# Expert block: ring depth of the gathers and stores, and the hand-over of the transposed hidden tile between PE, ScalarE and VectorE

A Trainium2 kernel in raw Bass, reviewed for correctness before it was run.

## The reference

~~~python
import numpy as np
import jax
import jax.numpy as jnp
def _softmax(x, axis=-1):
    return jax.nn.softmax(x, axis=axis)
def _gelu(x):
    return jax.nn.gelu(x, approximate=True)
def _silu(x):
    return jax.nn.silu(x)
def _sigmoid(x):
    return jax.nn.sigmoid(x)
def _layernorm(x, axis=-1, eps=1e-05):
    m = jnp.mean(x, axis=axis, keepdims=True)
    v = jnp.var(x, axis=axis, keepdims=True)
    return (x - m) / jnp.sqrt(v + eps)
def _scatter_add(tgt, idx, src, axis=0):
    return tgt.at[idx].add(src)
def _segment_sum(src, seg, n):
    return jax.ops.segment_sum(src, seg, n)
kernel_name = 'mk_recurrent_d1_jaxref_r4_35f635'
def setup_inputs(seed: int=0):
    np.random.seed(seed)
    _w = jnp.asarray
    def _L0_attn_setup():
        import jax, jax.numpy as jnp
        import numpy as np
        DIM = 256
        HID = int(DIM * 1.5)
        GHID = int(DIM * 2)
        K = 4
        ALPHA_LOG_SCALE = -8.0
        def _rmsnorm(x, gamma):
            n = jnp.linalg.norm(x, axis=-1, keepdims=True)
            return gamma * jnp.sqrt(jnp.asarray(x.shape[-1], x.dtype)) * (x / n)
        def _causal_depthwise_conv(x, w, b):
            xc = jnp.transpose(x, (0, 2, 1))
            xc = jnp.pad(xc, ((0, 0), (0, 0), (K - 1, 0)))
            y = jax.lax.conv_general_dilated(xc, w, window_strides=(1,), padding='VALID', dimension_numbers=('NCH', 'OIH', 'NCH'), feature_group_count=w.shape[0])
            y = y + b[None, :, None]
            return jnp.transpose(y, (0, 2, 1))
        def _linear_scan(alpha, x):
            def combine(c1, c2):
                a1, b1 = c1
                a2, b2 = c2
                return (a1 * a2, a2 * b1 + b2)
            _, h = jax.lax.associative_scan(combine, (alpha, x), axis=1)
            return h
        key = jax.random.key(seed)
        ks = jax.random.split(key, 8)
        N, T = (4, 512)
        x = jax.random.normal(ks[0], (N, T, DIM), jnp.float32)
        W_in = jax.random.normal(ks[1], (2 * HID, DIM), jnp.float32) * DIM ** (-0.5)
        conv_w = jax.random.normal(ks[2], (HID, 1, K), jnp.float32) * 0.25
        conv_b = jnp.zeros((HID,), jnp.float32)
        W_gates = jax.random.normal(ks[3], (2 * HID, HID), jnp.float32) * HID ** (-0.5)
        b_gates = jnp.zeros((2 * HID,), jnp.float32)
        forget_base = jnp.linspace(-4.323, -9.0, HID, dtype=jnp.float32)
        W_out = jax.random.normal(ks[4], (DIM, HID), jnp.float32) * HID ** (-0.5)
        W_grow = jax.random.normal(ks[5], (2 * GHID, DIM), jnp.float32) * DIM ** (-0.5)
        W_shrink = jax.random.normal(ks[6], (DIM, GHID), jnp.float32) * GHID ** (-0.5)
        gamma1 = jnp.ones((DIM,), jnp.float32)
        gamma2 = jnp.ones((DIM,), jnp.float32)
        return {'x': x, 'gamma1': gamma1, 'W_in': W_in, 'conv_w': conv_w, 'conv_b': conv_b, 'W_gates': W_gates, 'b_gates': b_gates, 'forget_base': forget_base, 'W_out': W_out, 'gamma2': gamma2, 'W_grow': W_grow, 'W_shrink': W_shrink}
    _L0_attn_in = _L0_attn_setup()
    def _L0_ffn_setup():
        import jax, jax.numpy as jnp
        import numpy as np
        B, T, D, E, H, K = (4, 512, 256, 8, 512, 2)
        key = jax.random.key(seed)
        k0, k1, k2, k3 = jax.random.split(key, 4)
        x = jax.random.normal(k0, (B, T, D), dtype=jnp.float32)
        router_w = jax.random.normal(k1, (E, D), dtype=jnp.float32) * D ** (-0.5)
        w1 = jax.random.normal(k2, (E, D, H), dtype=jnp.float32) * D ** (-0.5)
        w2 = jax.random.normal(k3, (E, H, D), dtype=jnp.float32) * H ** (-0.5)
        return {'x': x, 'router_w': router_w, 'w1': w1, 'w2': w2}
    _L0_ffn_in = _L0_ffn_setup()
    _d = {'L0_attn_x': _L0_attn_in['x'], 'L0_attn_gamma1': _L0_attn_in['gamma1'], 'L0_attn_W_in': _L0_attn_in['W_in'], 'L0_attn_conv_w': _L0_attn_in['conv_w'], 'L0_attn_conv_b': _L0_attn_in['conv_b'], 'L0_attn_W_gates': _L0_attn_in['W_gates'], 'L0_attn_b_gates': _L0_attn_in['b_gates'], 'L0_attn_forget_base': _L0_attn_in['forget_base'], 'L0_attn_W_out': _L0_attn_in['W_out'], 'L0_attn_gamma2': _L0_attn_in['gamma2'], 'L0_attn_W_grow': _L0_attn_in['W_grow'], 'L0_attn_W_shrink': _L0_attn_in['W_shrink'], 'L0_ffn_router_w': _L0_ffn_in['router_w'], 'L0_ffn_w1': _L0_ffn_in['w1'], 'L0_ffn_w2': _L0_ffn_in['w2']}
    _x0 = _d['L0_attn_x']
    _d['L0_attn_x'] = jax.random.normal(jax.random.fold_in(jax.random.key(seed), 1), (8, 1024, 256), dtype=_x0.dtype)
    del _x0
    return _d
def reference(L0_attn_x, L0_attn_gamma1, L0_attn_W_in, L0_attn_conv_w, L0_attn_conv_b, L0_attn_W_gates, L0_attn_b_gates, L0_attn_forget_base, L0_attn_W_out, L0_attn_gamma2, L0_attn_W_grow, L0_attn_W_shrink, L0_ffn_router_w, L0_ffn_w1, L0_ffn_w2):
    def _L0_attn_ref(x, gamma1, W_in, conv_w, conv_b, W_gates, b_gates, forget_base, W_out, gamma2, W_grow, W_shrink):
        import jax, jax.numpy as jnp
        import numpy as np
        DIM = 256
        HID = int(DIM * 1.5)
        GHID = int(DIM * 2)
        K = 4
        ALPHA_LOG_SCALE = -8.0
        def _rmsnorm(x, gamma):
            n = jnp.linalg.norm(x, axis=-1, keepdims=True)
            return gamma * jnp.sqrt(jnp.asarray(x.shape[-1], x.dtype)) * (x / n)
        def _causal_depthwise_conv(x, w, b):
            xc = jnp.transpose(x, (0, 2, 1))
            xc = jnp.pad(xc, ((0, 0), (0, 0), (K - 1, 0)))
            y = jax.lax.conv_general_dilated(xc, w, window_strides=(1,), padding='VALID', dimension_numbers=('NCH', 'OIH', 'NCH'), feature_group_count=w.shape[0])
            y = y + b[None, :, None]
            return jnp.transpose(y, (0, 2, 1))
        def _linear_scan(alpha, x):
            def combine(c1, c2):
                a1, b1 = c1
                a2, b2 = c2
                return (a1 * a2, a2 * b1 + b2)
            _, h = jax.lax.associative_scan(combine, (alpha, x), axis=1)
            return h
        xn = _rmsnorm(x, gamma1)
        u = jnp.einsum('btd,hd->bth', xn, W_in)
        gate, v = jnp.split(u, 2, axis=-1)
        v = _causal_depthwise_conv(v, conv_w, conv_b)
        g = jnp.einsum('bth,gh->btg', v, W_gates) + b_gates
        forget, inp = jnp.split(g, 2, axis=-1)
        log_alpha = ALPHA_LOG_SCALE * jax.nn.softplus(forget_base) * jax.nn.sigmoid(forget)
        alpha = jnp.exp(log_alpha)
        beta = jnp.sqrt(1.0 - alpha ** 2 + 1e-06)
        xg = beta * jax.nn.sigmoid(inp) * v
        h = _linear_scan(alpha, xg)
        hawk_out = jnp.einsum('bth,dh->btd', jax.nn.gelu(gate, approximate=False) * h, W_out)
        x = x + hawk_out
        xn2 = _rmsnorm(x, gamma2)
        grow = jnp.einsum('btd,gd->btg', xn2, W_grow)
        gate2, v2 = jnp.split(grow, 2, axis=-1)
        mlp = jnp.einsum('btg,dg->btd', jax.nn.gelu(gate2, approximate=False) * v2, W_shrink)
        return x + mlp
    def _L0_ffn_ref(x, router_w, w1, w2):
        import jax, jax.numpy as jnp
        import numpy as np
        B, T, D, E, H, K = (4, 512, 256, 8, 512, 2)
        Bb, Tt, Dd = x.shape
        N = Bb * Tt
        logits = jnp.einsum('btd,ed->bte', x, router_w)
        top_vals, top_idx = jax.lax.top_k(logits, K)
        top_w = jax.nn.softmax(top_vals, axis=-1)
        xf = x.reshape(N, Dd)
        h = jnp.einsum('nd,edh->enh', xf, w1)
        h = jnp.square(jax.nn.relu(h))
        y = jnp.einsum('enh,ehd->end', h, w2)
        idx_f = top_idx.reshape(N, K)
        w_f = top_w.reshape(N, K)
        y_sel = y[idx_f, jnp.arange(N)[:, None]]
        out = jnp.einsum('nk,nkd->nd', w_f, y_sel)
        return out.reshape(Bb, Tt, Dd)
    x = L0_attn_x
    xn = _layernorm(x, axis=-1)
    s = _L0_attn_ref(xn, L0_attn_gamma1, L0_attn_W_in, L0_attn_conv_w, L0_attn_conv_b, L0_attn_W_gates, L0_attn_b_gates, L0_attn_forget_base, L0_attn_W_out, L0_attn_gamma2, L0_attn_W_grow, L0_attn_W_shrink)
    g = _silu(_L0_ffn_ref(xn, L0_ffn_router_w, L0_ffn_w1, L0_ffn_w2))
    x = x + s * g
    return x
_drawn_inputs = setup_inputs
def setup_inputs(seed=0):
    import zlib
    import numpy as np
    out = dict(_drawn_inputs(seed))
    spreads = {'L0_attn_gamma1': (1.0, 0.2),
     'L0_attn_conv_b': (0.0, 0.1),
     'L0_attn_b_gates': (0.0, 0.535),
     'L0_attn_gamma2': (1.0, 0.2)}
    factors = {}
    for name, (base, spread) in spreads.items():
        noise = np.random.default_rng([zlib.crc32(name.encode()), seed]).standard_normal(out[name].shape)
        drawn = base * np.exp(spread * noise) if base else spread * noise
        out[name] = jnp.asarray(drawn.astype(out[name].dtype))
    for name, factor in factors.items():
        out[name] = (out[name] * factor).astype(out[name].dtype)
    return out
~~~

## The kernel before

This version passed the check below.

Parts that the change does not touch are left out, as marked.

~~~python
from contextlib import ExitStack
import concourse.bass as bass
from concourse import mybir
P = 128
F32 = mybir.dt.float32
F32R = mybir.dt.float32r
BF16 = mybir.dt.bfloat16
U32 = mybir.dt.uint32
I32 = mybir.dt.int32
ALU = mybir.AluOpType
ACT = mybir.ActivationFunctionType
AX_X = mybir.AxisListType.X
ds = bass.ds
LN_EPS = 1e-5
BETA_EPS = 1e-6
ALPHA_LOG_SCALE = -8.0
BIG = 3.0e38
GROUP = 4
class Chain:
    def __init__(self, eng, sem):
        self.eng, self.sem, self.n, self.base = eng, sem, 0, None
    def link(self, ins):
        ins.then_inc(self.sem, 1)
        self.n += 1
        self.eng.wait_ge(self.sem, self.n if self.base is None else self.base + self.n)
    def repeat(self, i, first, per_turn):
        self.base = (i - first) * per_turn
        self.mark = self.n
    def end_turn(self, turns, per_turn):
        assert self.n - self.mark == per_turn, (self.n - self.mark, per_turn)
        self.base = None
        self.n = self.mark + turns * per_turn
def normalise_and_route(nc, sb, t, x, router_w, w1, w2, xn_dram):
    N, D = x.shape
    E, _, H = w1.shape
    NT = N // P
    NG = NT // GROUP
    KD, KH = D // P, H // P
    GC = GROUP * P
    T = t["tiles"]
    WD = KD * H
# ... lines 42 to 45 left out
    with ExitStack() as ctx:
        def sem(name):
            return ctx.enter_context(nc.semaphore(name))
        def tile(name, shape, dt=F32):
            return ctx.enter_context(nc.sbuf_tensor(name, shape, dt))
# ... lines 51 to 115 left out
        xT_ps = ctx.enter_context(nc.psum_tensor("xT_ps", [P, 2, KD, GC], F32))
        lg_ps = ctx.enter_context(nc.psum_tensor("lg_ps", [P, 2, GC], F32))
        pf_ps = ctx.enter_context(nc.psum_tensor("pf_ps", [P, 2, NT * E], F32))
        ident = t["ident"]
        block = ctx.enter_context(nc.Block())
        TURNS = NG // 2
        @block.sync
        def _(sp):
            def group_of(view, g):
                return view[g] if isinstance(g, int) else view[ds(g, 1)].rearrange("o p q d -> (o p) q d")
            def expert_in(i):
                for src, dst, landed in ((w1_v, stage1, w1_in), (w2_v, stage2, w2_in)):
                    if not (isinstance(i, int) and i == 0):
                        sp.wait_ge(w_lo, 2 * i)
                    s = group_of(src, i)
# ... lines 131 to 151 left out
        def _(pool):
# ... lines 153 to 163 left out
            def split_low(i, first):
                for n, (stage, landed) in enumerate(((stage1, w1_in), (stage2, w2_in))):
                    pool.wait_ge(w_hi, 2 * i + n + 1)
                    at = ds(i * 2 * WD + n * WD, WD)
                    pool.tensor_tensor(t["w_lo"][:, at], stage[:], t["w_hi"][:, at].bitcast(F32),
                                       ALU.subtract).then_inc(w_lo, 1)
            with pool.Fori(0, E) as i:
                split_low(i, False)
        @block.scalar
        def _(act):
# ... lines 174 to 179 left out
            def turn(i, first, last):
                for j in range(2):
                    g = 2 * i + j
                    if not (last and j == 1):
                        deviations(g + 1, 1 - j, first and j == 0)
                    act.wait_ge(xT_psum, g + 1)
                    if not first:
                        act.wait_ge(lg_psum, g - 1)
                    for k in range(KD):
                        ev = act.activation(xT[:, j, k], xT_ps[:, j, k], ACT.Copy)
                    ev.then_inc(xT_ready, 1)
                    stage, landed = ((stage1, w1_in), (stage2, w2_in))[j]
                    act.wait_ge(landed, 16 * (i + 1))
                    act.activation(t["w_hi"][:, ds(i * 2 * WD + j * WD, WD)], stage[:], ACT.Copy).then_inc(w_hi, 1)
            act.wait_ge(pool_const, 1)
            deviations(0, 0, True)
# ... lines 196 to 202 left out
        def _(pe):
            pe.wait_ge(small_in, 16)
            pe.wait_ge(dve_const, 1)
            for k in range(KD):
                tr = pe.transpose(pf_ps[:, 0, k * E:(k + 1) * E], rrow[:, k * P:(k + 1) * P], ident[0:E, 0:E])
            tr.then_inc(rT_psum, 1)
            def transposes(g, j, first):
                pe.wait_ge(xn_ready, g + 1)
                if not first:
                    pe.wait_ge(xT_ready, g - 1)
                for k in range(KD):
                    for q in range(GROUP):
                        tr = pe.transpose(xT_ps[:, j, k, q * P:(q + 1) * P], xn[:, j, q, k * P:(k + 1) * P], ident[:])
                tr.then_inc(xT_psum, 1)
            def logits(g, j, copied):
                pe.wait_ge(xT_ready, g + 1)
# ... lines 219 to 242 left out
            def place(i, j, n, flags):
                pe.wait_ge(onehot_ready, 2 * i + j + 1)
                for c in range(2):
                    mm = pe.matmul(perm, ohb[:, j, c], oha[:, j, c].rearrange("p v a -> p (v a)"),
                                   start=flags[0] and c == 0, stop=flags[1] and c == 1)
                mm.then_inc(onehot_used, 1)
            place(0, 0, 0, (True, False))
# ... lines 250 to 256 left out
        def _(dve):
            ch = Chain(dve, dve_chain)
            dve.wait_ge(pool_const, 1)
            dve.tensor_scalar(ident[:], row_f[:], col_f[:], None, ALU.is_equal).then_inc(dve_const, 1)
            dve.tensor_scalar(tri[:], row_f[:], col_f[:], None, ALU.is_gt)
            def stats(g, i, j):
# ... lines 263 to 270 left out
            def finish(g, i, j, first):
# ... lines 272 to 278 left out
                for q in range(GROUP):
                    ins = dve.tensor_scalar(xn[:, j, q], xa[:, j, q], mv[:, j, q, 0:1], rstd[:, j, q:q + 1],
                                            ALU.subtract, ALU.mult)
                ins.then_inc(xn_ready, 1)
            def keep_logits(g, j):
# ... lines 284 to 316 left out
            for n in range(2):
                ch.link(dve.tensor_reduce(best[n][:], score[:], AX_X, ALU.max))
                ch.link(dve.tensor_tensor(wk[0][:], score[:], spread_e(best[n][:]), ALU.is_equal))
                ch.link(dve.scalar_tensor_tensor(wk[1][:], wk[0][:], float(E), spread_t(iota_e[:]), ALU.mult, ALU.subtract))
                ch.link(dve.tensor_reduce(ix[:], wk[1][:], AX_X, ALU.max))
                ch.link(dve.tensor_tensor(wk[2][:], wk[1][:], spread_e(ix[:]), ALU.is_equal))
# ... lines 323 to 327 left out
            dve.tensor_tensor(chosen[:], oh[0][:], oh[1][:], ALU.add).then_inc(chosen_ready, 1)
            dve.tensor_tensor(ix[:], best[1][:], best[0][:], ALU.subtract).then_inc(score_gap, 1)
            dve.wait_ge(prefix_psum, 1)
            ch.link(dve.tensor_copy(tot[:], pf_ps[:, 1].rearrange("p (t e) -> p e t", e=E)))
# ... lines 332 to 339 left out
            ch.link(dve.tensor_tensor_scan(end_e[:], tiles_e[:], zeros_nt[:, 0:E], 0.0, ALU.add, ALU.add))
            ch.link(dve.tensor_tensor(start_e[:], end_e[:], tiles_e[:], ALU.subtract))
            ch.link(dve.tensor_tensor(inc[:], inc[:], tot[:], ALU.subtract))
            ch.link(dve.scalar_tensor_tensor(tot[:], start_e[:].unsqueeze(2).to_broadcast([P, E, NT]), float(P),
                                             inc[:], ALU.mult, ALU.add))
# ... lines 345 to 369 left out
            dve.wait_ge(gap_exp, 1)
            ch.link(dve.tensor_scalar(den[:], dexp[:], 1.0, None, ALU.add))
            ch.link(dve.reciprocal(t["wts"][:, 0], den[:]))
            dve.tensor_tensor(t["wts"][:, 1], t["wts"][:, 0], dexp[:], ALU.mult)
            ch.link(dve.tensor_tensor(cmp_e[:], end_e[0:1].unsqueeze(1).to_broadcast([1, T, E]),
                                      iota_a[0:1].unsqueeze(2).to_broadcast([1, T, E]), ALU.is_le))
            ch.link(dve.tensor_reduce(texp_f[:], cmp_e[:], AX_X, ALU.add))
            dve.tensor_scalar(t["tile_expert"][:], texp_f[:], float(E - 1), float(2 * WD), ALU.min, ALU.mult)
            dve.wait_ge(onehot_used, NT)
            ch.link(dve.tensor_copy(tokf[:], lg_ps[:, 0, T:2 * T]))
            dve.scalar_tensor_tensor(t["token_of_slot"][:], tokf[:], float(P), lg_ps[:, 0, 0:T],
                                     ALU.mult, ALU.add).then_inc(routed, 1)
            dve.wait_ge(routed, 1)
def experts(nc, t, xn_dram, y_dram, raw_loads):
    T = t["tiles"]
    D = xn_dram.shape[1]
    KD = D // P
    H = t["H"]
    KH = H // P
    WD = KD * H
    E = t["E"]
    RING = 4
    with ExitStack() as ctx:
        def sem(name):
            return ctx.enter_context(nc.semaphore(name))
        def tile(name, shape, dt=F32):
            return ctx.enter_context(nc.sbuf_tensor(name, shape, dt))
        idx = [tile(f"idx{n}", [P, 1], U32) for n in range(RING)]
        xg = [tile(f"xg{n}", [P, D]) for n in range(RING)]
        x_hi = tile("x_hi", [P, 2, D], F32R)
        x_lo = tile("x_lo", [P, 2, D], F32R)
        relu = tile("relu", [P, 2, H])
        h2 = tile("h2", [P, 2, H])
        h_hi = tile("h_hi", [P, 2, H], F32R)
        h_lo = tile("h_lo", [P, 2, H], F32R)
        y_sb = tile("y_sb", [P, RING, D])
        spare = tile("spare_2", [1, RING])
        minus_half = tile("minus_half_2", [1, 1])
        x_ps = ctx.enter_context(nc.psum_tensor("x_ps", [P, 2, 512], F32))
        h_ps = ctx.enter_context(nc.psum_tensor("h_ps", [P, 2, 512], F32))
        hT_ps = ctx.enter_context(nc.psum_tensor("hT_ps", [P, 2, 512], F32))
        y_ps = ctx.enter_context(nc.psum_tensor("y_ps", [P, 2, 512], F32))
        raw_in = t["raw_in"]
        idx_ready = sem("idx_ready")
        gathered = [sem(f"gathered{n}") for n in range(RING)]
        x_turned, h_done, h_turned, y_done = sem("x_turned"), sem("h_done"), sem("h_turned"), sem("y_done")
        x_hi_ready, relu_ready, h_hi_ready = sem("x_hi_ready"), sem("relu_ready"), sem("h_hi_ready")
        x_lo_ready, h2_ready, h_lo_ready, y_copied = sem("x_lo_ready"), sem("h2_ready"), sem("h_lo_ready"), sem("y_copied")
        y_stored = [sem(f"y_stored{n}") for n in range(RING)]
        ident, w_hi, w_lo = t["ident"], t["w_hi"], t["w_lo"]
        block = ctx.enter_context(nc.Block())
        TURNS = T // RING
        assert T % RING == 0
        @block.gpsimd
        def _(pool):
            def pick(a, n, i):
                if not (isinstance(i, int) and i == 0):
                    pool.wait_ge(gathered[n], 16 * i)
                pool.tensor_copy(idx[n][:], t["token_of_slot"][:, ds(a, 1)]).then_inc(idx_ready, 1)
            def gather(a, n, i):
                if not (isinstance(i, int) and i == 0):
                    pool.wait_ge(x_turned, a - RING + 1)
                pool.wait_ge(idx_ready, a + 1)
# ... lines 433 to 449 left out
        def _(pe):
            def turn_x(a, n, i):
                pe.wait_ge(gathered[n % RING], 16 * (i + n // RING + 1))
                if not (isinstance(a, int) and a < 2):
                    pe.wait_ge(x_lo_ready, a - 1)
                for k in range(KD):
                    tr = pe.transpose(x_ps[:, n % 2, k * P:(k + 1) * P], xg[n % RING][:, k * P:(k + 1) * P], ident[:])
                tr.then_inc(x_turned, 1)
            def weights_of(a, count):
                _, starts = nc.values_load_multi_w_load_instructions(
                    t["tile_expert"][0:1, ds(a, count)], engines=[mybir.EngineType.PE],
                    min_val=0, max_val=(E - 1) * 2 * WD,
                    skip_runtime_bounds_check_because="block 1 caps the expert at E - 1")
                return starts
            def first_product(a, n, start):
                pe.wait_ge(x_lo_ready, a + 1)
                if not (isinstance(a, int) and a < 2):
                    pe.wait_ge(h2_ready, a - 1)
                for k in range(KD):
                    at = ds(start + k * H, H)
                    xs = slice(k * P, (k + 1) * P)
                    out = h_ps[:, n % 2, 0:H]
                    pe.matmul(out, x_hi[:, n % 2, xs], w_hi[:, at], start=(k == 0), stop=False)
                    pe.matmul(out, x_hi[:, n % 2, xs], w_lo[:, at], start=False, stop=False)
                    mm = pe.matmul(out, x_lo[:, n % 2, xs], w_hi[:, at], start=False, stop=(k == KD - 1))
                mm.then_inc(h_done, 1)
            def turn_h(a, n):
                pe.wait_ge(h2_ready, a + 1)
                if not (isinstance(a, int) and a < 2):
                    pe.wait_ge(h_lo_ready, a - 1)
                for k in range(KH):
                    tr = pe.transpose(hT_ps[:, n % 2, k * P:(k + 1) * P], h2[:, n % 2, k * P:(k + 1) * P], ident[:])
                tr.then_inc(h_turned, 1)
            def second_product(a, n, start):
                pe.wait_ge(h_lo_ready, a + 1)
                if not (isinstance(a, int) and a < 2):
                    pe.wait_ge(y_copied, a - 1)
                for k in range(KH):
                    at = ds(start + WD + k * D, D)
                    hs = slice(k * P, (k + 1) * P)
                    out = y_ps[:, n % 2, 0:D]
                    pe.matmul(out, h_hi[:, n % 2, hs], w_hi[:, at], start=(k == 0), stop=False)
                    pe.matmul(out, h_hi[:, n % 2, hs], w_lo[:, at], start=False, stop=False)
                    mm = pe.matmul(out, h_lo[:, n % 2, hs], w_hi[:, at], start=False, stop=(k == KH - 1))
                mm.then_inc(y_done, 1)
            def step(a, n, i, starts):
                last = isinstance(a, int) and a + 1 >= T
                if not (isinstance(a, int) and a + 2 >= T):
                    turn_x(a + 2, n + 2, i)
                turn_h(a, n)
                if not last:
                    first_product(a + 1, n + 1, starts[n + 1])
                second_product(a, n, starts[n])
            turn_x(0, 0, 0)
            turn_x(1, 1, 0)
            starts = weights_of(0, RING + 1)
            first_product(0, 0, starts[0])
            for n in range(RING):
                step(n, n, 0, starts)
            with pe.Fori(1, TURNS - 1) as i:
                starts = weights_of(RING * i, RING + 1)
                for n in range(RING):
                    step(RING * i + n, n, i, starts)
            starts = weights_of(T - RING, RING)
            for n in range(RING):
                step(T - RING + n, n, TURNS - 1, starts)
        @block.scalar
        def _(act):
            def high_x(a, n):
                act.wait_ge(x_turned, a + 1)
                if not (isinstance(a, int) and a < 2):
                    act.wait_ge(h_done, a - 1)
                act.activation(x_hi[:, n % 2], x_ps[:, n % 2, 0:D], ACT.Copy).then_inc(x_hi_ready, 1)
            def relu_h(a, n):
                act.wait_ge(h_done, a + 1)
                if not (isinstance(a, int) and a < 2):
                    act.wait_ge(h2_ready, a - 1)
                act.activation(relu[:, n % 2], h_ps[:, n % 2, 0:H], ACT.Relu).then_inc(relu_ready, 1)
            def high_h(a, n):
                act.wait_ge(h_turned, a + 1)
                if not (isinstance(a, int) and a < 2):
                    act.wait_ge(y_done, a - 1)
                act.activation(h_hi[:, n % 2], hT_ps[:, n % 2, 0:H], ACT.Copy).then_inc(h_hi_ready, 1)
            def step(a, n):
                if not (isinstance(a, int) and a + 2 >= T):
                    high_x(a + 2, n + 2)
                high_h(a, n)
                if not (isinstance(a, int) and a + 1 >= T):
                    relu_h(a + 1, n + 1)
            high_x(0, 0)
            high_x(1, 1)
            relu_h(0, 0)
            for n in range(RING):
                step(n, n)
            with act.Fori(1, TURNS - 1) as i:
                for n in range(RING):
                    step(RING * i + n, n)
            for n in range(RING):
                step(T - RING + n, n)
        @block.vector
        def _(dve):
            def low_x(a, n):
                dve.wait_ge(x_hi_ready, a + 1)
                if not (isinstance(a, int) and a < 2):
                    dve.wait_ge(h_done, a - 1)
                dve.tensor_tensor(x_lo[:, n % 2], x_ps[:, n % 2, 0:D], x_hi[:, n % 2].bitcast(F32),
                                  ALU.subtract).then_inc(x_lo_ready, 1)
            def square(a, n):
                dve.wait_ge(relu_ready, a + 1)
                if not (isinstance(a, int) and a < 2):
                    dve.wait_ge(h_turned, a - 1)
                dve.tensor_tensor(h2[:, n % 2], h_ps[:, n % 2, 0:H], relu[:, n % 2], ALU.mult).then_inc(h2_ready, 1)
            def low_h(a, n):
                dve.wait_ge(h_hi_ready, a + 1)
                if not (isinstance(a, int) and a < 2):
                    dve.wait_ge(y_done, a - 1)
                dve.tensor_tensor(h_lo[:, n % 2], hT_ps[:, n % 2, 0:H], h_hi[:, n % 2].bitcast(F32),
                                  ALU.subtract).then_inc(h_lo_ready, 1)
            def copy_y(a, n, i):
                dve.wait_ge(y_done, a + 1)
                if not (isinstance(i, int) and i == 0):
                    dve.wait_ge(y_stored[n], 16 * i)
                dve.tensor_copy(y_sb[:, n], y_ps[:, n % 2, 0:D]).then_inc(y_copied, 1)
            def step(a, n, i):
                if not (isinstance(a, int) and a + 2 >= T):
                    low_x(a + 2, n + 2)
                low_h(a, n)
                if not (isinstance(a, int) and a + 1 >= T):
                    square(a + 1, n + 1)
                copy_y(a, n, i)
            low_x(0, 0)
            low_x(1, 1)
            square(0, 0)
            for n in range(RING):
                step(n, n, 0)
            with dve.Fori(1, TURNS - 1) as i:
                for n in range(RING):
                    step(RING * i + n, n, i)
            for n in range(RING):
# ... lines 589 to 604 left out
def weight_plan(D, HID, GHID):
    plan, at = {}, 0
    for name, cols, chunks in (("in", 2 * HID, D // P), ("gates", 2 * HID, HID // P), ("out", D, HID // P),
                               ("grow", 2 * GHID, D // P), ("shrink", D, GHID // P)):
        plan[name] = (at, cols, chunks)
        at += cols * chunks
    return plan, at
def prepare_weights(nc, t):
    plan, total = t["plan"], t["plan_columns"]
    raw, w_hi, w_lo, ident = t["raw"], t["wa_hi"], t["wa_lo"], t["ident"]
    BANKS, PER = 4, 512 // P
    blocks = []
    for name, (at, cols, chunks) in plan.items():
        rows_in = chunks * P
        for k in range(chunks):
            for m in range(cols // P):
                blocks.append(at + m * rows_in + k * P)
    assert len(blocks) * P == total and len(blocks) % PER == 0
    batches = len(blocks) // PER
    with ExitStack() as ctx:
        w_ps = ctx.enter_context(nc.psum_tensor("w_ps", [P, BANKS, 512], F32))
        turned = ctx.enter_context(nc.semaphore("w_turned"))
        hi_done = ctx.enter_context(nc.semaphore("w_hi_done"))
        lo_done = ctx.enter_context(nc.semaphore("w_lo_done"))
        rate = ctx.enter_context(nc.semaphore("rate"))
        absf = ctx.enter_context(nc.sbuf_tensor("absf", [P, 3], F32))
        ex = ctx.enter_context(nc.sbuf_tensor("ex", [P, 3], F32))
        z = ctx.enter_context(nc.sbuf_tensor("z", [P, 3], F32))
        z2 = ctx.enter_context(nc.sbuf_tensor("z2", [P, 3], F32))
        poly = ctx.enter_context(nc.sbuf_tensor("poly", [P, 3], F32))
        chain = ctx.enter_context(nc.semaphore("dve_chain_2b"))
        block = ctx.enter_context(nc.Block())
        @block.tensor
        def _(pe):
            for n in range(batches):
                if n >= BANKS:
                    pe.wait_ge(lo_done, n - BANKS + 1)
                for q in range(PER):
                    at = blocks[n * PER + q]
                    tr = pe.transpose(w_ps[:, n % BANKS, q * P:(q + 1) * P], raw[:, at:at + P], ident[:])
                tr.then_inc(turned, 1)
        @block.scalar
        def _(act):
# ... lines 648 to 650 left out
            for n in range(batches):
                act.wait_ge(turned, n + 1)
                act.activation(w_hi[:, n * 512:(n + 1) * 512], w_ps[:, n % BANKS], ACT.Copy).then_inc(hi_done, 1)
        @block.vector
        def _(dve):
# ... lines 656 to 669 left out
            for n in range(batches):
                dve.wait_ge(hi_done, n + 1)
                at = slice(n * 512, (n + 1) * 512)
                dve.tensor_tensor(w_lo[:, at], w_ps[:, n % BANKS], w_hi[:, at].bitcast(F32),
                                  ALU.subtract).then_inc(lo_done, 1)
            dve.wait_ge(lo_done, batches)
def recurrent_and_mix(nc, t, x, xn_dram, y_dram, out, blocks_per_batch):
    N, D = x.shape
    B = GROUP * P
    NB = N // B
    plan = t["plan"]
    KD = D // P
    KV = plan["gates"][2]
    KG = plan["shrink"][2]
    HALO = 3
    assert blocks_per_batch == 2
    def rows(dram, b):
        v = dram.rearrange("(b q p) d -> b p q d", q=GROUP, p=P)
        return v[b] if isinstance(b, int) else v[ds(b, 1)].rearrange("o p q d -> (o p) q d")
    def room(eng, sem, value):
        if not isinstance(value, int) or value > 0:
            eng.wait_ge(sem, value)
    def real(b):
        return not isinstance(b, int) or 0 <= b < NB
    with ExitStack() as ctx:
        def sem(name):
            return ctx.enter_context(nc.semaphore(name))
        def tile(name, shape, dt=F32):
            return ctx.enter_context(nc.sbuf_tensor(name, shape, dt))
# ... lines 699 to 731 left out
        A_ps = ctx.enter_context(nc.psum_tensor("A_ps", [P, 4, 512], F32))
        T_ps = ctx.enter_context(nc.psum_tensor("T_ps", [P, KD, 512], F32))
        O_ps = ctx.enter_context(nc.psum_tensor("O_ps", [P, 2, 512], F32))
# ... lines 735 to 753 left out
        gated, out_mult, out_done = sem("gated"), sem("out_mult"), sem("out_done")
        w_hi, w_lo, ident = t["wa_hi"], t["wa_lo"], t["ident"]
        block = ctx.enter_context(nc.Block())
        def run(eng, period, chain=None):
# ... lines 758 to 793 left out
        def _(pe):
# ... lines 795 to 812 left out
            def turn(src, done):
                for k in range(KD):
                    for q in range(GROUP):
                        tr = pe.transpose(T_ps[:, k, q * P:(q + 1) * P], src[:, q, k * P:(k + 1) * P], ident[:])
                tr.then_inc(done, 1)
            def turn_x(b):
                if real(b):
# ... lines 820 to 857 left out
            def s4(b):
                if real(b):
                    pe.wait_ge(x2r_ready, b + 1)
                    pe.wait_ge(x_lo_ready, min(b + 3, NB) if isinstance(b, int) else b + 3)
                    turn(scaled, x2_turned)
            def s5(b):
# ... lines 864 to 866 left out
                for n in range(2 * KG):
                    c, half = n // 2, n % 2
                    if n >= 4:
                        pe.wait_ge((gelu2_done, gv_ready)[half], KG * b + c - 1)
                    elif not real(b + 2):
                        if n == 0:
# ... lines 873 to 877 left out
                    else:
                        pe.wait_ge(gate_done, KV * (b + 2) + n)
                    channels("grow", c + half * KG, (n + 2) % 4, x2T_hi, x2T_lo).then_inc(grow_done, 1)
            def s6(b):
                if not real(b):
                    return
                pe.wait_ge(gv_lo_ready, KG * (b + 1))
                for q in range(GROUP):
                    if q % 2 == 0:
                        pe.wait_ge(hawk_added, min(2 * b + q // 2 + 3, 2 * NB) if isinstance(b, int) else 2 * b + q // 2 + 3)
                    mm = tokens("shrink", q, gv_hi, gv_lo)
                    if q % 2:
# ... lines 890 to 903 left out
        def _(act):
# ... lines 905 to 911 left out
            def copy_v(b):
                for c in range(KV):
                    act.wait_ge(in_done, 2 * KV * b + c + 1)
                    room(act, conv_done, KV * (b - 1) + c + 1)
                    act.activation(vraw[:, c, HALO:], A_ps[:, c % 4], ACT.Copy).then_inc(v_copied, 1)
            def gelu_gate(b, par):
                for c in range(KV):
# ... lines 919 to 921 left out
            def high_v(b, c):
                if real(b):
                    act.wait_ge(conv_done, KV * b + c + 1)
                    room(act, g_done, 2 * KV * b)
                    act.activation(v_hi[:, c], vc[:, c], ACT.Copy).then_inc(v_hi_ready, 1)
            def high_x2(b):
                act.wait_ge(x2_turned, b + 1)
# ... lines 929 to 937 left out
            def high_gv(b, c):
                if real(b):
                    act.wait_ge(gv_ready, KG * b + c + 1)
                    room(act, mlp_done, 2 * b)
                    act.activation(gv_hi[:, c], gv[:, c % 2], ACT.Copy).then_inc(gv_hi_ready, 1)
            def gates(b, ms):
                if not real(b):
# ... lines 945 to 954 left out
            def high_gh(b):
                if real(b):
                    for c in range(KV):
                        act.wait_ge(gh_ready, KV * b + c + 1)
                        room(act, hawk_done, 2 * b)
                        act.activation(gh_hi[:, c], beta_h[:, c], ACT.Copy).then_inc(gh_hi_ready, 1)
            def decay(b):
                for c in range(KV):
# ... lines 963 to 970 left out
            def period(p, par):
                def squares(b, bpar):
                    if real(b):
                        act.wait_ge(hawk_added, 2 * b + 2)
                        act.wait_ge(x_turned, min(b + 3, NB) if isinstance(b, int) else b + 3)
                        for q in range(GROUP):
                            ins = act.activation(scaled[:, q], x2[:, bpar, q], ACT.Square, accum_out=n2[:, q:q + 1])
# ... lines 978 to 1015 left out
        def _(dve):
# ... lines 1017 to 1030 left out
            def low(b, gamma, hi, lo, hi_ready, lo_ready, used, value):
                dve.wait_ge(hi_ready, b + 1)
                room(dve, used, value)
                for k in range(KD):
                    ins = dve.scalar_tensor_tensor(lo[:, k], T_ps[:, k], gamma[:, k:k + 1], hi[:, k].bitcast(F32),
                                                   ALU.mult, ALU.subtract)
                ins.then_inc(lo_ready, 1)
            def low_x(b):
# ... lines 1039 to 1065 left out
            def low_v(b, c):
                if real(b):
                    dve.wait_ge(v_hi_ready, KV * b + c + 1)
                    room(dve, g_done, 2 * KV * b)
                    dve.tensor_tensor(v_lo[:, c], vc[:, c], v_hi[:, c].bitcast(F32),
                                      ALU.subtract).then_inc(v_lo_ready, 1)
            def add_mlp(b, par):
                for n in range(2):
# ... lines 1074 to 1076 left out
            def add_hawk(b, par):
                dve.wait_ge(x2_in[par], 16 * (b // 2 + 1) if isinstance(b, int) else (b - par) * 8 + 16)
                for n in range(2):
                    dve.wait_ge(hawk_done, 2 * b + n + 1)
# ... lines 1081 to 1094 left out
            def low_gh(b):
                for c in range(KV):
                    dve.wait_ge(gh_hi_ready, KV * b + c + 1)
                    room(dve, hawk_done, 2 * b)
                    dve.tensor_tensor(gh_lo[:, c], beta_h[:, c], gh_hi[:, c].bitcast(F32),
                                      ALU.subtract).then_inc(gh_lo_ready, 1)
            def multiply(b, c):
                if real(b):
# ... lines 1103 to 1107 left out
            def low_gv(b, c):
                if real(b):
                    dve.wait_ge(gv_hi_ready, KG * b + c + 1)
                    room(dve, mlp_done, 2 * b)
                    dve.tensor_tensor(gv_lo[:, c], gv[:, c % 2], gv_hi[:, c].bitcast(F32),
                                      ALU.subtract).then_inc(gv_lo_ready, 1)
            def period(p, par):
                b = p - 2
# ... lines 1116 to 1157 left out
        def _(pool):
            def period(p, par):
# ... lines 1160 to 1180 left out
                if real(b):
                    pool.wait_ge(n2_ready, b + 1)
                    pool.tensor_tensor(r2[:], n2[:], minus_half[:], ALU.pow).then_inc(r2_ready, 1)
                    room(pool, moe_ready, b)
                    room(pool, gated, b)
                    for n in range(2):
                        room(pool, y_in[n], 16 * GROUP * b)
                    pool.tensor_copy(yidx[:], t["slots"][:, :, ds(GROUP * b, GROUP)]).then_inc(yidx_ready, 1)
                    pool.wait_ge(yidx_ready, b + 1)
                    pool.tensor_tensor(spare[:], minus_half[0:1, 0:1], minus_half[0:1, 0:1], ALU.add)
                    for n, dst in enumerate((ya, yb)):
                        for q in range(GROUP):
                            pool.indirect_dma_start(dst[:, q], None, y_dram,
                                                    bass.IndirectOffsetOnAxis(ap=yidx[:, n, q:q + 1], axis=0)
                                                    ).then_inc(y_in[n], 16)
            pool.wait_ge(const_ready, 1)
            run(pool, period)
def build(nc, x, gamma1, W_in, conv_w, conv_b, W_gates, b_gates, forget_base, W_out, gamma2, W_grow, W_shrink,
          router_w, w1, w2, out, xn_dram, y_dram):
    batches, S, D = x.shape
    N = batches * S
    E, _, H = w1.shape
    HID, GHID = W_out.shape[1], W_shrink.shape[1]
    T = 2 * N // P + E
    T = -(-T // 4) * 4
    xf = x.rearrange("b s d -> (b s) d")
    of = out.rearrange("b s d -> (b s) d")
    plan, columns = weight_plan(D, HID, GHID)
    with ExitStack() as ctx:
        def keep(name, shape, dt=F32):
            return ctx.enter_context(nc.sbuf_tensor(name, shape, dt))
        t = dict(tiles=T, E=E, H=H, plan=plan, plan_columns=columns)
        t["ident"] = keep("ident", [P, P])
        t["r1"] = keep("r1", [P, N // P])
        t["slots"] = keep("slots", [P, 2, N // P], U32)
        t["wts"] = keep("wts", [P, 2, N // P])
        t["token_of_slot"] = keep("token_of_slot", [P, T], U32)
        t["tile_expert"] = keep("tile_expert", [1, T], I32)
        t["conv_w"] = keep("conv_w_sb", [P, HID // P, 4])
        t["conv_b"] = keep("conv_b_sb", [P, HID // P])
        t["b_gates"] = keep("b_gates_sb", [P, 2 * HID // P])
        t["forget_base"] = keep("forget_sb", [P, HID // P])
        t["log_rate"] = keep("log_rate", [P, HID // P])
        t["gamma1"] = keep("gamma1_sb", [P, D // P])
        t["gamma2"] = keep("gamma2_sb", [P, D // P])
        t["raw_in"] = ctx.enter_context(nc.semaphore("raw_in"))
        ctx.enter_context(nc.allow_non_contiguous_dma(reason="small vectors, one element a partition"))
        with ExitStack() as moe:
            WE = E * 2 * (D // P) * H
            t["w_hi"] = moe.enter_context(nc.sbuf_tensor("w_hi", [P, WE], F32R))
            t["w_lo"] = moe.enter_context(nc.sbuf_tensor("w_lo", [P, WE], F32R))
            normalise_and_route(nc, None, t, xf, router_w, w1, w2, xn_dram)
            t["raw"] = moe.enter_context(nc.sbuf_tensor("raw", [P, columns], F32))
            loads = []
            for name, w in (("in", W_in), ("gates", W_gates), ("out", W_out), ("grow", W_grow), ("shrink", W_shrink)):
                at, cols, chunks = plan[name]
                loads.append((t["raw"][:, at:at + cols * chunks].rearrange("p (m k) -> p m k", k=chunks * P),
                              w.rearrange("(m p) k -> p m k", p=P)))
            loads.append((t["conv_w"][:], conv_w.rearrange("(c p) o k -> p c (o k)", p=P)))
            for name, v in (("conv_b", conv_b), ("b_gates", b_gates), ("forget_base", forget_base),
                            ("gamma1", gamma1), ("gamma2", gamma2)):
                loads.append((t[name][:], v.rearrange("(c p) -> p c", p=P)))
            experts(nc, t, xn_dram, y_dram, loads)
        t["wa_hi"] = keep("wa_hi", [P, columns], F32R)
        t["wa_lo"] = keep("wa_lo", [P, columns], F32R)
        prepare_weights(nc, t)
        recurrent_and_mix(nc, t, xf, xn_dram, y_dram, of, S // (GROUP * P))
INPUTS = ["L0_attn_x", "L0_attn_gamma1", "L0_attn_W_in", "L0_attn_conv_w", "L0_attn_conv_b", "L0_attn_W_gates",
          "L0_attn_b_gates", "L0_attn_forget_base", "L0_attn_W_out", "L0_attn_gamma2", "L0_attn_W_grow",
          "L0_attn_W_shrink", "L0_ffn_router_w", "L0_ffn_w1", "L0_ffn_w2"]
def kernel(**inputs):
    import numpy as np
    import concourse.bacc as bacc
    from concourse.bass_utils import run_bass_kernel_spmd
    nc = bacc.Bacc("TRN2", target_bir_lowering=False, num_devices=1)
    arrays, args = {}, []
    for name in INPUTS:
        a = np.ascontiguousarray(inputs[name])
        arrays[f"in_{name}"] = a
        args.append(nc.dram_tensor(f"in_{name}", a.shape, mybir.dt.from_np(a.dtype), kind="ExternalInput").ap())
    b, s, d = inputs["L0_attn_x"].shape
    e = inputs["L0_ffn_w1"].shape[0]
    tiles = -(-(2 * b * s // P + e) // 4) * 4
    out = nc.dram_tensor("out_0", (b, s, d), F32, kind="ExternalOutput").ap()
    xn_dram = nc.dram_tensor("xn_rows", (b * s, d), F32, kind="Internal").ap()
    y_dram = nc.dram_tensor("y_rows", (tiles * P, d), F32, kind="Internal").ap()
    build(nc, *args, out, xn_dram, y_dram)
    r = run_bass_kernel_spmd(nc, [arrays], core_ids=[0])
    return r.results[0]["out_0"]
~~~

## The change

The expert block is meant to keep more row gathers and result stores in flight, so the ring grows from four slots to eight and the tile count is rounded to that ring. The transposed hidden activations are split into two halves, one in each bank of `hT_ps`. ScalarE can then round the second half while VectorE takes the remainder of the first, and the second product can start on half of its contraction. The semaphores `h_hi_ready` and `h_lo_ready` now count two per tile.

~~~diff
--- before.py
+++ after.py
@@ -15,8 +15,9 @@
 BETA_EPS = 1e-6
 ALPHA_LOG_SCALE = -8.0
 BIG = 3.0e38
 GROUP = 4
+RING = 8
 class Chain:
     def __init__(self, eng, sem):
         self.eng, self.sem, self.n, self.base = eng, sem, 0, None
     def link(self, ins):
@@ -387,9 +388,8 @@
     H = t["H"]
     KH = H // P
     WD = KD * H
     E = t["E"]
-    RING = 4
     with ExitStack() as ctx:
         def sem(name):
             return ctx.enter_context(nc.semaphore(name))
         def tile(name, shape, dt=F32):
@@ -474,18 +474,20 @@
                     mm = pe.matmul(out, x_lo[:, n % 2, xs], w_hi[:, at], start=False, stop=(k == KD - 1))
                 mm.then_inc(h_done, 1)
             def turn_h(a, n):
                 pe.wait_ge(h2_ready, a + 1)
-                if not (isinstance(a, int) and a < 2):
-                    pe.wait_ge(h_lo_ready, a - 1)
+                if not (isinstance(a, int) and a < 1):
+                    pe.wait_ge(h_lo_ready, 2 * a)
                 for k in range(KH):
-                    tr = pe.transpose(hT_ps[:, n % 2, k * P:(k + 1) * P], h2[:, n % 2, k * P:(k + 1) * P], ident[:])
+                    part, at = k // (KH // 2), k % (KH // 2) * P
+                    tr = pe.transpose(hT_ps[:, part, at:at + P], h2[:, n % 2, k * P:(k + 1) * P], ident[:])
                 tr.then_inc(h_turned, 1)
             def second_product(a, n, start):
-                pe.wait_ge(h_lo_ready, a + 1)
                 if not (isinstance(a, int) and a < 2):
                     pe.wait_ge(y_copied, a - 1)
                 for k in range(KH):
+                    if k % (KH // 2) == 0:
+                        pe.wait_ge(h_lo_ready, 2 * a + k // (KH // 2) + 1)
                     at = ds(start + WD + k * D, D)
                     hs = slice(k * P, (k + 1) * P)
                     out = y_ps[:, n % 2, 0:D]
                     pe.matmul(out, h_hi[:, n % 2, hs], w_hi[:, at], start=(k == 0), stop=False)
@@ -528,9 +530,10 @@
             def high_h(a, n):
                 act.wait_ge(h_turned, a + 1)
                 if not (isinstance(a, int) and a < 2):
                     act.wait_ge(y_done, a - 1)
-                act.activation(h_hi[:, n % 2], hT_ps[:, n % 2, 0:H], ACT.Copy).then_inc(h_hi_ready, 1)
+                for part, half in enumerate((slice(0, H // 2), slice(H // 2, H))):
+                    act.activation(h_hi[:, n % 2, half], hT_ps[:, part, 0:H // 2], ACT.Copy).then_inc(h_hi_ready, 1)
             def step(a, n):
                 if not (isinstance(a, int) and a + 2 >= T):
                     high_x(a + 2, n + 2)
                 high_h(a, n)
@@ -559,13 +562,14 @@
                 if not (isinstance(a, int) and a < 2):
                     dve.wait_ge(h_turned, a - 1)
                 dve.tensor_tensor(h2[:, n % 2], h_ps[:, n % 2, 0:H], relu[:, n % 2], ALU.mult).then_inc(h2_ready, 1)
             def low_h(a, n):
-                dve.wait_ge(h_hi_ready, a + 1)
                 if not (isinstance(a, int) and a < 2):
                     dve.wait_ge(y_done, a - 1)
-                dve.tensor_tensor(h_lo[:, n % 2], hT_ps[:, n % 2, 0:H], h_hi[:, n % 2].bitcast(F32),
-                                  ALU.subtract).then_inc(h_lo_ready, 1)
+                for part, half in enumerate((slice(0, H // 2), slice(H // 2, H))):
+                    dve.wait_ge(h_hi_ready, 2 * a + part + 1)
+                    dve.tensor_tensor(h_lo[:, n % 2, half], hT_ps[:, part, 0:H // 2], h_hi[:, n % 2, half].bitcast(F32),
+                                      ALU.subtract).then_inc(h_lo_ready, 1)
             def copy_y(a, n, i):
                 dve.wait_ge(y_done, a + 1)
                 if not (isinstance(i, int) and i == 0):
                     dve.wait_ge(y_stored[n], 16 * i)
@@ -1201,9 +1205,9 @@
     N = batches * S
     E, _, H = w1.shape
     HID, GHID = W_out.shape[1], W_shrink.shape[1]
     T = 2 * N // P + E
-    T = -(-T // 4) * 4
+    T = -(-T // RING) * RING
     xf = x.rearrange("b s d -> (b s) d")
     of = out.rearrange("b s d -> (b s) d")
     plan, columns = weight_plan(D, HID, GHID)
     with ExitStack() as ctx:
@@ -1259,9 +1263,9 @@
         arrays[f"in_{name}"] = a
         args.append(nc.dram_tensor(f"in_{name}", a.shape, mybir.dt.from_np(a.dtype), kind="ExternalInput").ap())
     b, s, d = inputs["L0_attn_x"].shape
     e = inputs["L0_ffn_w1"].shape[0]
-    tiles = -(-(2 * b * s // P + e) // 4) * 4
+    tiles = -(-(2 * b * s // P + e) // RING) * RING
     out = nc.dram_tensor("out_0", (b, s, d), F32, kind="ExternalOutput").ap()
     xn_dram = nc.dram_tensor("xn_rows", (b * s, d), F32, kind="Internal").ap()
     y_dram = nc.dram_tensor("y_rows", (tiles * P, d), F32, kind="Internal").ap()
     build(nc, *args, out, xn_dram, y_dram)
~~~

## The check

The check is the build for the chip, then a run in the instruction-level simulator with its race detector on. The run must end, and the outputs must be finite and agree with the reference within bounds. The ways it can end:

A. it passes
B. a data race: two accesses to the same memory (SBUF, PSUM or DRAM) that nothing orders, a PSUM bank conflict among them
C. a semaphore race: a wait that different increments can meet, or an increment or clear that is not ordered with a wait and can change what the wait sees
D. deadlock or hang: instructions wait on each other for ever, whether the build finds the cycle, the simulator stops, or the run times out
E. NaN or inf turns up in an output or on the way
F. wrong values: finite, but they differ from the reference by more than the check allows
G. a read of memory that was never written or still holds another tile's data, or an access out of bounds
H. the build refuses the kernel: no space, an operand or instruction that the hardware rules do not allow, or a check of the builder such as low-precision accumulation
I. the chip stops the program with an error

## The review, before the run

**Shapes.** N = 8192, so NT = 64 and T = 2·64 + 8 = 136, already a multiple of 8. T is unchanged, so the `lg_ps[:, 0, T:2 * T]` layout and `y_dram` are unchanged too. TURNS = 17. The static first turn covers tiles 0..7, `Fori(1, TURNS - 1)` covers 8..127, and the static last turn covers 128..135. `tile_expert` is read at most at 120 + 9 = 129, then from 128 to 136. RING is even, so `n % 2` still matches the parity of the tile.

**`hT_ps`, the place that changes most.** The old code alternated banks by tile; now both banks belong to one tile.
- With KH = 4, the chunks k = 0..3 land at (0,0), (0,128), (1,0), (1,128). `hT_ps[:, part, 0:H // 2]` reads exactly those 256 columns, and chunks 0,1 and 2,3 match `half` and `hs`. Everything read was written.
- Reuse: PE waits `pe.wait_ge(h_lo_ready, 2 * a)` before transposing tile a. That is both VectorE halves of tiles 0..a-1. Each VectorE half waited for its ScalarE half, so ScalarE's reads are covered too. Tile 0 needs no wait; tile 1 waits for 2.
- Bank conflicts: VectorE reads part 0 only after `h_hi_ready` reaches 2a+1, while ScalarE reads part 1 in the other bank. VectorE reads part 1 only after 2a+2. PE writes neither bank until both are drained.

**Counts.** ScalarE increments `h_hi_ready` twice per tile and VectorE increments `h_lo_ready` twice, 272 each over 136 tiles. Every visible wait on them has been rescaled: `2 * a`, `2 * a + k // (KH // 2) + 1` (2a+1 at k = 0, 2a+2 at k = 2), and `2 * a + part + 1`. Each has one incrementing engine working in order. `h_turned`, `y_done` and `h2_ready` still step once per tile.

**`h_hi` and `h_lo`.** Tile a reuses the buffer of tile a-2. Both writers wait for `y_done` at a-1, after `second_product(a-2)`, which itself waited for both VectorE halves. While PE reads the first half, the other engines write only the disjoint second half.

**The second product.** Its PE wait falls inside an accumulation group, but PE issues nothing else there and `y_ps` is still guarded by `y_copied`. The order of the sum is unchanged, so the numerics are too.

**Deadlock.** PE step a runs `turn_x(a+2)`, `turn_h(a)`, `first_product(a+1)`, `second_product(a)`. The new wait in `turn_h(a)` asks for `low_h(a-1)`, which `second_product(a-1)` already required, so no new edge closes a cycle. `high_h(a)` needs `h_turned` a+1 and `low_h(a)` needs only ScalarE and an older `y_done`; both arrive before `second_product(a)` blocks.

**Ring.** `turn_x` waits on `gathered[n % RING]` at `16 * (i + n // RING + 1)`; n+2 = 8 and 9 wrap to slots 0 and 1 of the next turn. Gather a waits `x_turned` at a-7, so slot n was read first. `pick` waits for the old gather before rewriting `idx[n]`. `copy_y` waits `y_stored[n]` at 16·i. Each slot has its own semaphore.

**Space.** `w_hi` and `w_lo` take 128 KiB per partition, `raw` 30, the x and h tiles 20, `xg` 8, `y_sb` 8, and kept tensors about 3. That is about 197 KiB, against the 208 KiB the Trainium skill's SBUF page gives as usable on trn2. PSUM stays at eight banks. Eight more semaphores are modest against the 256 on the core, of which some are reserved.

**Least trust.** `weights_of(a, RING + 1)` now holds nine PE register values instead of five, through a loader whose limits are not shown. Next come the omitted gather and store loops, which had a local `RING` and should follow the new one. The starts' range is safe: 7·2048 + 1024 + 768 + 256 = 16384, the width of `w_hi`.

Chances: A 84, B 3, C 2, D 3, E 1, F 1, G 1, H 4, I 1.

Forecast: A

## The result

The version passed the check.

## An earlier try

An earlier version of this change failed with a data race:

~~~text
PsumBankConflict: PSUM bank conflict (core 0): DVE READ(hT_ps) and the earlier Activation READ(hT_ps) both use PSUM bank 4, partitions 0-31, and nothing orders them: the earlier instruction is Activation instruction #87 and engine DVE is only synchronized with Activation instructions through #86. Two engines may not access one 2048-byte PSUM bank within the same 32-partition quadrant at the same time, reads included and whether or not their bytes overlap (here partitions 0-127 on Activation and 0-127 on DVE): the bank is one single-ported RAM per partition and the hardware does not arbitrate. On trn2 the NEFF runs to completion and NRT reports TRAINIUM_NC_ERROR_TYPE_PSUM_COLLISION (NRT_EXEC_COMPLETED_WITH_ERR, code 1004), a colliding read can return corrupted data and a colliding Activation or DVE write is mostly dropped; measured for every pairing of a PE write, an Activation read or write and a DVE read or write in one block, clean across quadrants and across banks. Order the two with a semaphore wait, or put them on different banks. (neuron-cc's scheduler fences such pairs, in a pass concourse does not run; Tile serializes the accesses to each PSUM bank.)
[cut]
~~~

From that version to this one:

~~~diff
--- before.py
+++ after.py
@@ -469,22 +469,23 @@
                     at = ds(start + k * H, H)
                     xs = slice(k * P, (k + 1) * P)
                     out = h_ps[:, n % 2, 0:H]
                     pe.matmul(out, x_hi[:, n % 2, xs], w_hi[:, at], start=(k == 0), stop=False)
                     pe.matmul(out, x_hi[:, n % 2, xs], w_lo[:, at], start=False, stop=False)
                     mm = pe.matmul(out, x_lo[:, n % 2, xs], w_hi[:, at], start=False, stop=(k == KD - 1))
                 mm.then_inc(h_done, 1)
             def turn_h(a, n):
                 pe.wait_ge(h2_ready, a + 1)
-                if not (isinstance(a, int) and a < 2):
-                    pe.wait_ge(h_lo_ready, 2 * a - 2)
+                if not (isinstance(a, int) and a < 1):
+                    pe.wait_ge(h_lo_ready, 2 * a)
                 for k in range(KH):
-                    tr = pe.transpose(hT_ps[:, n % 2, k * P:(k + 1) * P], h2[:, n % 2, k * P:(k + 1) * P], ident[:])
+                    part, at = k // (KH // 2), k % (KH // 2) * P
+                    tr = pe.transpose(hT_ps[:, part, at:at + P], h2[:, n % 2, k * P:(k + 1) * P], ident[:])
                 tr.then_inc(h_turned, 1)
             def second_product(a, n, start):
                 if not (isinstance(a, int) and a < 2):
                     pe.wait_ge(y_copied, a - 1)
                 for k in range(KH):
                     if k % (KH // 2) == 0:
                         pe.wait_ge(h_lo_ready, 2 * a + k // (KH // 2) + 1)
                     at = ds(start + WD + k * D, D)
                     hs = slice(k * P, (k + 1) * P)
@@ -524,20 +525,20 @@
             def relu_h(a, n):
                 act.wait_ge(h_done, a + 1)
                 if not (isinstance(a, int) and a < 2):
                     act.wait_ge(h2_ready, a - 1)
                 act.activation(relu[:, n % 2], h_ps[:, n % 2, 0:H], ACT.Relu).then_inc(relu_ready, 1)
             def high_h(a, n):
                 act.wait_ge(h_turned, a + 1)
                 if not (isinstance(a, int) and a < 2):
                     act.wait_ge(y_done, a - 1)
-                for half in (slice(0, H // 2), slice(H // 2, H)):
-                    act.activation(h_hi[:, n % 2, half], hT_ps[:, n % 2, half], ACT.Copy).then_inc(h_hi_ready, 1)
+                for part, half in enumerate((slice(0, H // 2), slice(H // 2, H))):
+                    act.activation(h_hi[:, n % 2, half], hT_ps[:, part, 0:H // 2], ACT.Copy).then_inc(h_hi_ready, 1)
             def step(a, n):
                 if not (isinstance(a, int) and a + 2 >= T):
                     high_x(a + 2, n + 2)
                 high_h(a, n)
                 if not (isinstance(a, int) and a + 1 >= T):
                     relu_h(a + 1, n + 1)
             high_x(0, 0)
             high_x(1, 1)
             relu_h(0, 0)
@@ -560,19 +561,19 @@
                 dve.wait_ge(relu_ready, a + 1)
                 if not (isinstance(a, int) and a < 2):
                     dve.wait_ge(h_turned, a - 1)
                 dve.tensor_tensor(h2[:, n % 2], h_ps[:, n % 2, 0:H], relu[:, n % 2], ALU.mult).then_inc(h2_ready, 1)
             def low_h(a, n):
                 if not (isinstance(a, int) and a < 2):
                     dve.wait_ge(y_done, a - 1)
                 for part, half in enumerate((slice(0, H // 2), slice(H // 2, H))):
                     dve.wait_ge(h_hi_ready, 2 * a + part + 1)
-                    dve.tensor_tensor(h_lo[:, n % 2, half], hT_ps[:, n % 2, half], h_hi[:, n % 2, half].bitcast(F32),
+                    dve.tensor_tensor(h_lo[:, n % 2, half], hT_ps[:, part, 0:H // 2], h_hi[:, n % 2, half].bitcast(F32),
                                       ALU.subtract).then_inc(h_lo_ready, 1)
             def copy_y(a, n, i):
                 dve.wait_ge(y_done, a + 1)
                 if not (isinstance(i, int) and i == 0):
                     dve.wait_ge(y_stored[n], 16 * i)
                 dve.tensor_copy(y_sb[:, n], y_ps[:, n % 2, 0:D]).then_inc(y_copied, 1)
             def step(a, n, i):
                 if not (isinstance(a, int) and a + 2 >= T):
                     low_x(a + 2, n + 2)
~~~

## Which parts matter

Each of these was run through the same check:

- the change without its part at lines 478 to 488 (from `if not (isinstance(a, int) and a < 2):`) of the kernel before: read memory that it had not written, or went out of bounds ("RuntimeError: Attempt to read data for psum tensor hT_ps (id: 6) accessed memory that's potentially conflicting with /   - lg_ps (line 118, ")
- the change without its part at lines 532 to 532 (from `act.activation(h_hi[:, n % 2], hT_ps[:, n % 2, 0:H], ACT.Copy).then_in`) of the kernel before: read memory that it had not written, or went out of bounds ("RuntimeError: Attempt to read data for psum tensor hT_ps (id: 6) accessed memory that's potentially conflicting with /   - lg_ps (line 118, ")
- the change without its part at lines 563 to 567 (from `dve.wait_ge(h_hi_ready, a + 1)`) of the kernel before: read memory that it had not written, or went out of bounds ("RuntimeError: Attempt to read data for psum tensor hT_ps (id: 6) accessed memory that's potentially conflicting with /   - lg_ps (line 118, ")

## Why

**What decided it.** The earlier try already split the tile into halves, but kept both in one bank: `hT_ps[:, n % 2, half]` on ScalarE and on VectorE. VectorE's wait `h_hi_ready, 2 * a + part + 1` lets it start on half 0 once ScalarE's first copy is done, while ScalarE's second copy may still run. The detector reported that pair: VectorE was synchronised with ScalarE only through #86, and #87 was reading the same bank. The two reads touched disjoint columns, which does not help, because the message counts reads in one bank "whether or not their bytes overlap".

The passing version keeps those waits and moves the data. Half `part` of every tile lies in `hT_ps[:, part, 0:H // 2]`. With H = 512, half 0 fills 256 columns of one bank and half 1 fills 256 columns of the other. While VectorE reads part 0, the only part of `hT_ps` that ScalarE can be reading is part 1. VectorE reads part 1 only after 2a+2, when ScalarE's second copy is finished.

The diff between the two versions also raises the wait in `turn_h`. That wait orders PE against the readers. The conflict was between ScalarE and VectorE, so the new layout is what cured it.

**The three engines must agree on the layout.**
- Without the PE part, `turn_h(0, 0)` fills all 512 columns of one bank, and the new readers look for half 1 in the other.
- Without the ScalarE part, or without the VectorE part, that engine reads columns 0:512 of one bank, of which PE wrote only 0:256.

All three runs stopped on a read of `hT_ps` that met bytes of `lg_ps` from the earlier block. The message does not name the reading engine, but each case fits. These runs stop on the read, so they say nothing about the semaphore counts alone.

**Reuse of the two banks.** Both banks now belong to one tile, so tile a may overwrite them only after both remainders of tile a-1. `pe.wait_ge(h_lo_ready, 2 * a)` says so, and each VectorE half has itself waited for its ScalarE half.

In the code order of `step`, `second_product(a-1)` comes before `turn_h(a)`, and its wait at k = 2 is 2(a-1)+2 = 2a. The wait in `turn_h` is therefore already implied. The old value 2a-2 should have been harmless with this order of calls, and would matter if `turn_h` were moved ahead of that product (not run).

**Counts.** Each tile adds two to `h_hi_ready` and two to `h_lo_ready`. `second_product` waits for 2a+1 at k = 0 and 2a+2 at k = 2. A single wait for 2a+1 would leave the reads of the second half of `h_hi` and `h_lo` unordered (not run). In `low_h`, a wait for 2a+1 on both halves could put VectorE and ScalarE back on one bank (not run).

**Buffers of the previous pair of tiles.** `h_hi` and `h_lo` of tile a replace those of tile a-2. Both writers wait for `y_done` at a-1, which counts tiles 0 to a-2.

**Ring.** T is 136, or 17 turns of eight, and was already a multiple of eight. RING is even, so `n % 2` keeps the tile's parity across turns. The gather's `a - RING + 1` and the `16 * (i + n // RING + 1)` in `turn_x` follow the new depth. The build accepted nine register values and the larger tiles.

**Not settled.** No run isolates the ring depth or any single wait. Whether the split gains time is not shown.

## On a chip

The Trainium skill's page "PSUM — Partial Sum Buffer" says that two engines reading one bank and quadrant at once raise an error and mostly return wrong data. On the chip the split therefore rests on the same bank layout and semaphore order that the race detector accepted. Nothing shown is a run on a chip, so speed and float32r rounding there remain open.

## The review in hindsight

The forecast was right, and the deciding step was the bank check: "VectorE reads part 0 only after `h_hi_ready` reaches 2a+1, while ScalarE reads part 1 in the other bank." That is exactly the pair on which the earlier try failed, and the review closed it by the bank index and not by disjoint columns. Working out the chunk positions (0,0), (0,128), (1,0), (1,128) also covered the layout agreement that the three runs with a part left out show to be needed.

One thing was left unsaid, though nothing in it was wrong: the reuse paragraph credits `pe.wait_ge(h_lo_ready, 2 * a)` with the protection. The deadlock paragraph notes that `second_product(a-1)` "already required" the same thing, but does not conclude that the wait is redundant in this order. "Least trust" went to the register loader and the omitted loops, a fair choice once the banks were closed.

## What to carry to other kernels

When one hand-over through PSUM is split so that two engines work on it at once, check the bank of each part and not its columns: two engines reading disjoint columns of one bank at once, in the same 32-partition quadrant, are still a conflict. Check that the parts lie in different banks or that the second engine waits until the first has left the bank; the waits for the data and for the reuse of the banks have to be checked as well. When a part moves to another bank, follow the writer and every reader together, because with a single engine left on the old layout a reader can meet bytes that the writer did not put there for it.
